# A change to a kernel

A Trainium2 kernel in raw Bass. Each change is traced through the code before it is run; then its result is given, and at the end why.

## The inputs

From the reference program:

~~~python
kernel_name = 'mk_conv_attn_hybrid_d2_conv_nchw512_r2_e1adaa'
~~~

The reference program's inputs, by name, type and shape:

~~~text
x: float32 [4, 256, 32, 32]
L0_conv_wk: float32 [128, 256]
L0_conv_bk: float32 [128]
L0_conv_wv: float32 [128, 256]
L0_conv_bv: float32 [128]
L0_conv_wq: float32 [128, 256]
L0_conv_bq: float32 [128]
L0_conv_wwg: float32 [128, 128]
L0_conv_bn1_g: float32 [128]
L0_conv_bn1_b: float32 [128]
L0_conv_bn1_m: float32 [128]
L0_conv_bn1_v: float32 [128]
L0_conv_wout: float32 [256, 128]
L0_conv_bout: float32 [256]
L0_conv_bn2_g: float32 [256]
L0_conv_bn2_b: float32 [256]
L0_conv_bn2_m: float32 [256]
L0_conv_bn2_v: float32 [256]
L1_attn_w_qkv: float32 [256, 768]
L1_attn_w_out: float32 [256, 256]
L1_attn_b_out: float32 [256]
L1_ffn_Wr: float32 [256, 8]
L1_ffn_W1: float32 [8, 256, 1024]
L1_ffn_b1: float32 [8, 1024]
L1_ffn_W2: float32 [8, 1024, 256]
L1_ffn_b2: float32 [8, 256]
~~~

## The kernel

This version passes the check below. Parts that the changes do not touch are left out, as marked.

~~~python
from contextlib import ExitStack
import concourse.bass as bass
from concourse import mybir
F32 = mybir.dt.float32
F16 = mybir.dt.float16
I32 = mybir.dt.int32
ALU = mybir.AluOpType
ACT = mybir.ActivationFunctionType
X_AXIS = mybir.AxisListType.X
P = 128
B, C, N = 4, 256, 1024
CC = C // P
NT = N // P
HALF = 512
# ... lines 15 to 19 left out
E, HID = 8, 1024
HC = HID // P
TT = 256
TILES = (2 * B * N) // TT + E - 1
REGION = B * N + TT
TABLE = TILES + 1
# ... lines 26 to 32 left out
MAX_AT = [[((st >= 4), int(st < 4 or st >= 12), (st - (4 if 4 <= st < 12 else 12)) % 16 * 2 + n)
           for n in range(2)] for st in range(16)]
ROW_AT = (4, 12)
PROJECT_AT, STATS_AT, SD_AT, RSTD_AT, NORM_AT, HIGH_AT = (0, 4, 7, 8), (6, 13), 13, 14, (14, 15, 16, 17), (16, 18)
TURN_AT, LOGIT_AT, PICK_AT, GATE_AT, RANK_AT = (18, 20, 22, 23), 24, (24, 26, 28, 29), 30, 30
ROW_USES = 48 + 1
# ... lines 39 to 48 stand in the diff
    def sem(name):
        return ctx.enter_context(nc.semaphore(name))
    def scratch(name, shape, dt):
        return nc.dram_tensor(name, shape, dt, kind="Internal").ap()
    q_hi_d, q_lo_d = scratch("q_hi_d", (B * C, N), F16), scratch("q_lo_d", (B * C, N), F16)
    k_hi_d, k_lo_d = scratch("k_hi_d", (B * C, N), F16), scratch("k_lo_d", (B * C, N), F16)
# ... lines 55 to 62 stand in the diff
            return ctx.enter_context(nc.sbuf_tensor(name, shape, dt))
        WB = sb("WB", [P, E, WE], F16)
        WORK = sb("WORK", [P, 17664], F32)
        PP = [ctx.enter_context(nc.psum_tensor(f"PP{i}", [P, 2 * HALF], F32)) for i in range(4)]
        identf = sb("identf", [P, P], F32)
        ident16 = sb("ident16", [P, P], F16)
        below16 = sb("below16", [P, P], F16)
        ones16 = sb("ones16", [P, P], F16)
        onesf = sb("onesf", [P, D], F32)
        wr16 = sb("wr16", [P, CC, 2, E], F16)
        b1c = sb("b1c", [P, E, HC], F32)
        vec = sb("vec", [P, 32], F32)
        small = sb("small", [P, 8, 8], F32)
        bst = sb("bst", [P, NT, 6], F32)
        mv = sb("mv", [P, NT, 2], F32)
        nmax = sb("nmax", [P, NT], F32)
        rsum = sb("rsum", [P, NT], F32)
        rinv = sb("rinv", [P, NT], F32)
        mxp = sb("mxp", [P, 16, 2], F32)
        mx = sb("mx", [P, 2, 16], F32)
# ... lines 83 to 91 stand in the diff
        cum16 = sb("cum16", [P, NT + 1, E], F16)
        pick16 = sb("pick16", [P, NT, E], F16)
        rt = sb("rt", [P, 7, NT, E], F32)
        rs = sb("rs", [P, 6, NT], F32)
        def word_view(a, n):
            return WORK[:, a:a + n]
        o = [0]
        def take(n):
            o[0] += n
            assert o[0] <= 17664
            return word_view(o[0] - n, n)
        X = take(2048).rearrange("p (c n) -> p c n", c=CC)
        QV = take(2048)
        q_sb, v_sb = QV[:, 0:N], QV[:, N:2 * N]
        kT = take(1024)
        PA = take(3072)
        prob = [PA[:, i * N:(i + 1) * N] for i in range(3)]
        y1 = PA[:, 0:N]
        lnT = PA[:, 0:2048].rearrange("p (c n) -> p c n", c=CC)
        tok = take(2048).rearrange("p (t c) -> p t c", t=NT)
        VT = tok
        QS = take(2048)
        ln = QS.rearrange("p (t c) -> p t c", t=NT)
        qs = QS.bitcast(F16).rearrange("p (u s n) -> p u s n", u=2, s=2)
        stage = take(2048).rearrange("p (u n) -> p u n", u=2)
        kTs = take(384).rearrange("p (u o) -> p u o", u=3)
        wqkv_sb = take(1536).rearrange("p (c n) -> p c n", c=CC)
        wqT = take(256).rearrange("p (c n) -> p c n", c=CC)
        wvT = take(256).rearrange("p (c n) -> p c n", c=CC)
        kwT = take(256).rearrange("p (c n) -> p c n", c=CC)
        woT = take(256).rearrange("p (c n) -> p c n", c=CC)
        kb = take(128)
        bob = take(256)
# ... lines 125 to 131 left out
        QP = take(4096).bitcast(F16).rearrange("p (u f h n) -> p u f h n", u=2, f=2, h=GH)
        VV = [take(1024).rearrange("p (j d) -> p j d", j=NT)]
        KP = [None, take(2048).bitcast(F16).rearrange(stacked, h=GH)]
        OS = take(2048).rearrange("p (g n) -> p g n", g=GROUPS)
        t1 = take(2048).rearrange("p (t c) -> p t c", t=NT)
        VV.append(take(1024).rearrange("p (j d) -> p j d", j=NT))
# ... lines 138 to 156 stand in the diff
        thr = TB[:, 32:48]
        seq, seqc = TB[:, 48:88], TB[:, 88:128]
# ... lines 159 to 173 stand in the diff
        ob = [take(1024).rearrange("p (c n) -> p c n", c=CC) for _ in range(2)]
        def parity(before):
            return before % 2 if isinstance(before, int) else ROW_USES - TAIL_USES
        def shared_bank(k):
            return PP[3][:, (k % 2) * HALF:(k % 2 + 1) * HALF]
        def hidden_bank(k):
            return PP[k // 2 % 2][:, (k % 2) * HALF:(k % 2) * HALF + TT]
        def turned_bank(u):
            return PP[3][:, u * HALF:(u + 1) * HALF].bitcast(F16)
        S = {}
        def s(name):
            if name not in S:
                S[name] = sem(name)
            return S[name]
        for name in ("ld_w ld_x0 ld_x1 x_used pool_const pe_prep dve_prep act_prep mv_prep "
                     "q_made v_made k_made q_kept v_kept k_kept sc_made max_kept exp_kept ks_kept "
                     "av_made y1_kept cv_made cv_kept x1_kept tk_made tk_kept_a tk_kept_v stat_kept "
                     "sd_kept ln_kept lnT_made lnT_kept_a lnT_kept_v qk_made qhi_kept qlo_kept vt_made "
                     "vt_kept_a vt_kept_v res0_kept st_res0 st_v st_q0 st_q1 "
                     "ld_stage0 ld_stage1 scaled split_hi split_lo st_last wts_split "
                     "ld_g0 ld_g1 sum_kept rin_kept rstd_kept ld_nm00 ld_nm01 ld_nm10 ld_nm11 st_made e_kept pv_made nrm_kept "
                     "c_made c_kept nm_kept nmT_made nmr_kept ld_wo ld_res0 pr_made stat1_kept "
# ... lines 196 to 203 stand in the diff
        BO, G2, BB2, M2, V2, S2, BE2 = (10 + 2 * i for i in range(7))
        @block.sync
        def _(sp):
            for name in PLACES.split():
                sp.sem_inc(s(name), FREE)
            col = lambda a: a.rearrange("(p o) -> p o", o=1)
            n_w = 0
            for dst, src in ((wq_raw, wq), (wv_raw, wv), (wk_raw, wk),
# ... lines 212 to 214 left out
                             (bob, b_out.rearrange("(o c) -> o c", o=1).broadcast_to((P, C))),
# ... lines 216 to 228 left out
            def load_x(n, c):
                sp.dma_start(X[:, c], xv[bass.ds(n, 1), :, c, :].rearrange("o p n -> p (o n)"))\
                  .then_inc(s(f"ld_x{c}"), 16)
            def load_q(b, g, par):
                for r, src in enumerate((q_hi_d, q_hi_d, q_lo_d)):
                    part = src[bass.ds(b * C + g * P, P), :].rearrange("(h d) (f n) -> d h f n", d=D, f=2)
# ... lines 235 to 237 left out
            def load_k(b, g, par):
                for r, src in enumerate((k_hi_d, k_lo_d, k_hi_d)):
                    part = src[bass.ds(b * C + g * P, P), :].rearrange("(h d) n -> d h n", d=D)
                    sp.dma_start(KP[par][r * D:(r + 1) * D], part).then_inc(s(f"ld_g{par}"), 16)
            def load_v(b, g, par):
                sp.dma_start(VV[par], v_d[bass.ds(b * N, N), g * P:(g + 1) * P]
# ... lines 244 to 248 left out
            def tokens(b, last):
# ... lines 250 to 253 left out
                else:
                    sp.wait_ge(s("x_used"), 2 * B)
                    for name, n in (("st_v", 16), ("st_q0", 64), ("st_q1", 64)):
# ... lines 257 to 260 left out
                sp.dma_start(res0_d[bass.ds(b * N, N), :].rearrange("(t p) c -> p t c", p=P), tok)\
                  .then_inc(s("st_res0"), 16)
                for u in range(4):
                    sp.wait_ge(s("qlo_kept"), FREE + b * 4 + (u + 1))
                    for k in range(2):
                        dst = qk_d[u // 2][k][bass.ds(b * C + (u % 2) * P, P), :]
# ... lines 267 to 272 left out
                sp.dma_start(v_d[bass.ds(b * N, N), :].rearrange("(t p) c -> p t c", p=P), VT)\
# ... lines 274 to 276 left out
            with sp.Fori(0, B - 1) as b:
# ... lines 278 to 280 left out
            sp.wait_ge(s("st_q0"), FREE + 64 * B)
            sp.wait_ge(s("st_q1"), FREE + 64 * B)
# ... lines 283 to 289 left out
            def store_res1(tail, n):
                sp.wait_ge(s("ln1_kept"), n * 4)
                sp.dma_start(res1_d[bass.ds(tail * N, N), :].rearrange("(t p) c -> p t c", p=P), t1)\
                  .then_inc(s("st_res1"), 16)
            def attend(b, first):
                for g in range(GROUPS):
# ... lines 296 to 298 left out
                    else:
# ... lines 300 to 303 left out
                        sp.sem_inc(s("t1_free"), 1)
                        sp.dma_start(t1, res0_d[bass.ds(b * N, N), :].rearrange("(t p) c -> p t c", p=P))\
# ... lines 306 to 310 left out
            with sp.Fori(1, B) as b:
# ... lines 312 to 315 left out
            sp.dma_start(b2b, b2.rearrange("(o e) c -> o e c", o=1).broadcast_to((P, E, C)))\
# ... lines 317 to 328 left out
            for e in range(E):
                r = sp.value_load(zrow[0:1, e:e + 1], min_val=0, max_val=E * REGION - TT)
                sp.dma_start(list_d[bass.ds(r, TT), :].rearrange("(a p) c -> p a c", p=P), zero)\
                  .then_inc(s("st_zero"), 16)
            sp.wait_ge(s("st_zero"), 16 * E)
# ... lines 334 to 359 stand in the diff
                for f in range(2):
                    sp.wait_ge(s("f_out"), FREE + b * 2 + (f + 1))
                    sp.dma_start(ov[bass.ds(b, 1), :, :, f * HALF:(f + 1) * HALF]
                                 .rearrange("o p c n -> p (o c) n"), ob[f]).then_inc(s(f"st_out{f}"), 16)
            sp.wait_ge(s("st_out0"), FREE + 16 * B)
            sp.wait_ge(s("st_out1"), FREE + 16 * B)
        @block.gpsimd
        def _(pool):
            def one_where(m, op, base):
                pool.affine_select(out=m[:, :], in_=m[:, :], compare_op=op, fill=1.0, base=base,
                                   pattern=[[-1, P]], channel_multiplier=1)
# ... lines 371 to 373 left out
            pool.memset(onesf[:, :], 1.0)
            pool.drain()
            one_where(identf, ALU.not_equal, 0)
            one_where(ident16, ALU.not_equal, 0)
            one_where(below16, ALU.is_ge, 0)
# ... lines 379 to 384 stand in the diff
            for e in [E - 2, E - 1] + list(range(E - 2)):
                for c in range(CC):
                    parts.append((e, w1[e].rearrange("(c p) n -> p c n", p=P)[:, c, :], c * HID, CC * HID))
                for c in range(2):
                    src = w2[e].rearrange("(k p) n -> p k n", p=P)[:, c * 4:c * 4 + 4, :]
                    parts.append((e, src, 2 * CC * HID + c * HID, HC * C))
# ... lines 391 to 397 left out
            for i, (e, _, at, gap) in enumerate(parts):
# ... lines 399 to 406 left out
            def normalise(g, f, n):
                out_at = OS[:, g, f * HALF:(f + 1) * HALF]
                pool.wait_ge(s("rin_kept"), n + 1)
                pool.tensor_tensor(out_at, out_at, rin, ALU.mult).then_inc(s("nrm_kept"), 1)
            def tail_low(n):
                for part in range(2):
                    here = slice(part * NT // 2, (part + 1) * NT // 2)
                    pool.wait_ge(s("hi_kept"), n * 2 + (part - 1))
                    pool.tensor_tensor(rows[:, here, 1, :], ln32[:, here], rows[:, here, 0, :], ALU.subtract)\
                        .then_inc(s("rows_kept"), 1)
# ... lines 417 to 427 stand in the diff
            normalise(0, 0, 0)
            normalise(0, 1, 1)
            normalise(1, 0, 2)
            with pool.Fori(1, B) as b:
# ... lines 432 to 436 left out
                scatter(b)
                scattered(b)
            normalise(1, 1, B * 4 - 1)
            for k in range(B * N // TT):
# ... lines 441 to 466 stand in the diff
            act.activation(vec[:, 24:27], vec[:, 24:27], ACT.Sqrt).then_inc(s("act_prep"), 1)
            act.wait_ge(s("dve_prep"), 2)
            def keep_q(n):
                act.wait_ge(s("q_made"), n + 1)
# ... lines 471 to 474 left out
            def split_weights(b, i):
# ... lines 476 to 479 left out
                hi = WB[:, bass.ds(e, 1), at:at + HID].rearrange("p o n -> p (o n)")
                act.activation(hi, w, ACT.Copy, scale=WSCALE)
                act.activation(w, w, ACT.Copy, scale=WSCALE).then_inc(s("split_hi"), 1)
            def tokens(b, last):
# ... lines 484 to 508 left out
                for u in range(4):
# ... lines 510 to 512 left out
                    act.activation(qs[:, u % 2, 0], PP[(u + 2) % 4][:, :], ACT.Copy,
                                   scale=C ** -0.5 if u < 2 else 1.0).then_inc(s("qhi_kept"), 1)
# ... lines 515 to 522 left out
            with act.Fori(0, B - 1) as b:
# ... lines 524 to 535 left out
            def tail_high(part, n):
                act.wait_ge(s("ln1_kept"), n * 4 + (2 * part - 2))
                if part == 0:
                    act.wait_ge(s("listed"), n)
                here = slice(part * NT // 2, (part + 1) * NT // 2)
                act.activation(rows[:, here, 0, :], ln32[:, here], ACT.Copy).then_inc(s("hi_kept"), 1)
            def keep_sums(g, f, n):
                act.wait_ge(s("pv_made"), n * 8 + (FREE + 8))
                act.wait_ge(s("nrm_kept"), FREE + n)
                act.activation(OS[:, g, f * HALF:(f + 1) * HALF], PP[2][:, 0:HALF], ACT.Copy)
                act.activation(rin, PP[2][:, HALF:2 * HALF], ACT.Copy).then_inc(s("sum_kept"), 1)
# ... lines 547 to 569 left out
            with act.Fori(1, B) as b:
# ... lines 571 to 579 left out
            def gelus(t, u, at):
                e = act.value_load(tile_e[0:1, at], min_val=0, max_val=E - 1)
                for k in range(HC):
                    act.wait_ge(s("h_made"), t * HC + (k + 1))
                    act.activation(hid[u][:, k], hidden_bank(k), ACT.Gelu,
                                   bias=b1c[:, bass.ds(e, 1), k], scale=1.0 / WSCALE)\
                       .then_inc(s("h_kept"), 1)
            gelus(0, 0, slice(0, 1))
            with act.Fori(0, (TILES - 1) // 2) as i:
                for u in (1, 0):
                    act.wait_ge(s("hs_kept"), FREE + i * 8 + (0 if u else 4))
                    gelus(i * 2 + (1 if u else 2), u, bass.ds(i * 2 + (1 if u else 2), 1))
            with act.Fori(0, B) as b:
                for f in range(2):
                    act.wait_ge(s("fT_made"), FREE + b * 2 + (f + 1))
                    act.wait_ge(s(f"st_out{f}"), FREE + b * 16)
                    act.activation(ob[f], PP[f][:, :].rearrange("p (c n) -> p c n", c=CC), ACT.Copy)\
                       .then_inc(s("f_out"), 1)
        @block.tensor
        def _(pe):
            def product(dst, pairs, sem_name=None):
                for n, (lhsT, rhs) in enumerate(pairs):
# ... lines 602 to 606 left out
            for c in range(CC):
                cols = slice(c * P, (c + 1) * P)
# ... lines 609 to 618 left out
            def halves(dst, w, src, sem_name):
                for h in range(2):
                    n = slice(h * HALF, (h + 1) * HALF)
                    product(dst[:, n], [(w(c), src[:, c, n]) for c in range(CC)],
                            sem_name if h else None)
            def project_x(n, first):
                for c in range(CC):
                    pe.wait_ge(s(f"ld_x{c}"), n * 16 + 16)
                    for dst, w, name in ((PP[0], wqT, "q_made"), (PP[1], wvT, "v_made")):
                        for h in range(2):
                            here = slice(h * HALF, (h + 1) * HALF)
                            mm = pe.matmul(dst[:, here], w[:, c], X[:, c, here],
# ... lines 631 to 635 left out
                for t in range(NT):
                    at = slice(t * P, (t + 1) * P)
                    product(PP[2][:, at], [(X[:, c, at], kwT[:, c]) for c in range(CC)],
                            "k_made" if t == NT - 1 else None)
            def tokens(b, last):
                def scores(i):
# ... lines 642 to 651 left out
                    for h in range(2):
                        product(PP[i % 3][:, h * HALF:(h + 1) * HALF],
                                [(v_sb[:, i * P:(i + 1) * P], q_sb[:, h * HALF:(h + 1) * HALF])],
                                "sc_made" if h else None)
                def weigh(i):
# ... lines 657 to 660 left out
                    for h in range(2):
                        mm = pe.matmul(PP[3][:, h * HALF:(h + 1) * HALF], kTs[:, i % 3],
                                       prob[i % 3][:, h * HALF:(h + 1) * HALF],
# ... lines 664 to 676 left out
                for c in range(CC):
# ... lines 678 to 684 left out
                    pe.sem_inc(s("x_used"), 1)
# ... lines 686 to 718 left out
            def max_half(n, k, f, par, before):
                h, i = n // 4, n % 4
                pe.matmul(next_bank(before), QP[0:QK_ROWS, par, f, h, i * P:(i + 1) * P],
                          KP[par][0:QK_ROWS, h, k * HALF:(k + 1) * HALF],
# ... lines 723 to 727 left out
            def tail_project(c, before, n):
                bank = next_bank(before)
                pe.wait_ge(s("nrm_kept"), FREE + n * 4 - (1 if c < 2 else 0))
                for t in range(2):
                    tok_at = slice((2 * c + t) * P, (2 * c + t + 1) * P)
                    product(bank[:, t * C:(t + 1) * C], [(OS[:, k, tok_at], wo_sb[:, k]) for k in range(CC)],
                            "c_made" if t else None)
            def tail_turn(c, before, n):
                bank = next_bank(before).bitcast(F16)
                pe.wait_ge(s("rows_kept"), n * 2 - (1 if c < 2 else 0))
                for t in range(2):
                    for q in range(4):
                        mm = pe.transpose(bank[:, (4 * t + q) * P:(4 * t + q + 1) * P],
                                          rows[:, 2 * c + t, q // 2, (q % 2) * P:(q % 2 + 1) * P], ident16[:, :])
# ... lines 742 to 755 left out
            def attend(b, first):
                before = ROW_USES if first else b * (2 * GROUP_USES + TAIL_USES) + (ROW_USES - TAIL_USES)
                uses[0] = 0
                def weigh_heads(g, st):
                    par, f, j = g % 2, st // 8, st % 8
                    pe.wait_ge(s("e_kept"), b * 64 + (g * 32 + st * 2 + 2))
                    if j == 0:
                        pe.wait_ge(s("sum_kept"), b * 4 + (FREE + g * 2 + f))
                    for h in range(GH):
                        pe.matmul(PP[2][h * D:(h + 1) * D, 0:HALF], VV[par][:, j, h * D:(h + 1) * D],
                                  PR[:, st % 2, h], start=(j == 0), stop=(j == 7))
                def sum_heads(st):
                    for h in range(GH):
                        mm = pe.matmul(PP[2][h * D:(h + 1) * D, HALF:2 * HALF], onesf[:, :],
                                       PR[:, st % 2, h], start=(st % 8 == 0), stop=(st % 8 == 7))
                    mm.then_inc(s("pv_made"), 1)
                for g in range(GROUPS):
                    for st in range(16):
# ... lines 774 to 778 left out
                        more, mf, _ = MAX_AT[st][0]
                        mg = (g + more) % 2
                        halves = [(n, k) for _, _, n in MAX_AT[st] for k in range(2)]
                        for pr in range(2):
                            if not (first and g + st == 0):
                                pe.wait_ge(s("e_kept"), b * 64 + (g * 32 + st * 2 + pr - 1))
                            for h in (2 * pr, 2 * pr + 1):
                                mm = pe.matmul(PP[pr][:, (h % 2) * HALF:(h % 2 + 1) * HALF],
# ... lines 787 to 821 left out
            pe.wait_ge(s("kone_kept"), 2)
            attend(0, True)
            with pe.Fori(1, B) as b:
                attend(b, False)
            pe.wait_ge(s("e_kept"), B * 64)
            for lhsT, at in ((VV[1][:, 7], 0), (None, HALF)):
                for h in range(GH):
                    mm = pe.matmul(PP[2][h * D:(h + 1) * D, at:at + HALF],
                                   onesf[:, :] if lhsT is None else lhsT[:, h * D:(h + 1) * D],
# ... lines 831 to 844 left out
            def expert(at):
                return pe.value_load(tile_e[0:1, at], min_val=0, max_val=E - 1)
            def weights(e, off, n):
                return WB[:, bass.ds(e, 1), off:off + n].rearrange("p o n -> p (o n)")
            def turn(t, u, n_load):
# ... lines 850 to 852 left out
                for q in range(4):
                    for a in range(2):
                        at = q * TT + a * P
                        mm = pe.transpose(turned_bank(u)[:, at:at + P],
                                          xs[u][:, a, q // 2, (q % 2) * P:(q % 2 + 1) * P], ident16[:, :])
# ... lines 858 to 867 left out
            def second(t, u, e):
                pe.wait_ge(s("hs_kept"), FREE + t * 4 + 4)
                for a in range(2):
                    product(PP[2][:, u * HALF + a * C:u * HALF + (a + 1) * C],
                            [(hs[u][:, d, k, a * P:(a + 1) * P], weights(e, 2 * CC * HID + (w * HC + k) * C, C))
                             for w, d in MEET for k in range(HC)], "y_made" if a else None)
            turn(0, 0, 16)
            first(0, 0, expert(slice(0, 1)))
            turn(1, 1, 16)
            with pe.Fori(0, (TILES - 1) // 2) as i:
                e0 = expert(bass.ds(i * 2, 1))
                e1 = expert(bass.ds(i * 2 + 1, 1))
                e2 = expert(bass.ds(i * 2 + 2, 1))
                first(i * 2 + 1, 1, e1)
                turn(i * 2 + 2, 0, i * 16 + 32)
                pe.wait_ge(s("y_kept"), FREE + i * 2)
                second(i * 2, 0, e0)
                first(i * 2 + 2, 0, e2)
                turn(i * 2 + 3, 1, i * 16 + 32)
                pe.wait_ge(s("y_kept"), FREE + i * 2)
                second(i * 2 + 1, 1, e1)
            pe.wait_ge(s("y_kept"), FREE + TILES - 2)
            second(TILES - 1, 0, expert(slice(TILES - 1, TILES)))
            with pe.Fori(0, B) as b:
                for f in range(2):
                    pe.wait_ge(s("f_kept"), FREE + b * 2 + (f + 1))
                    pe.wait_ge(s("f_out"), FREE + b * 2)
                    for c in range(CC):
                        for t in range(4):
                            mm = pe.transpose(PP[f][:, c * HALF + t * P:c * HALF + (t + 1) * P],
                                              tf[f][:, t, c * P:(c + 1) * P], identf[:, :])
                    mm.then_inc(s("fT_made"), 1)
        @block.vector
        def _(dve):
            def per_tile(a):
                return a.unsqueeze(2).broadcast_to((P, a.shape[1], E))
            def per_expert(a, n):
                return a.unsqueeze(1).broadcast_to((P, n, E))
            dve.wait_ge(s("pe_prep"), 1)
            dve.wait_ge(s("ld_w"), 16 * LOADS)
# ... lines 908 to 914 stand in the diff
            dve.tensor_scalar(wr16[:, :, 0, :], wr_raw, WSCALE, None, ALU.mult)
            dve.memset(cum16[:, 0, :], 0.0)
            dve.drain()
            dve.scalar_tensor_tensor(out=wr16[:, :, 1, :], in0=wr_raw, scalar=WSCALE, in1=wr16[:, :, 0, :],
                                     op0=ALU.mult, op1=ALU.subtract).then_inc(s("dve_prep"), 1)
# ... lines 920 to 922 left out
            dve.tensor_tensor(vec[:, S1:S1 + 1], vec[:, 27:28], vec[:, G1:G1 + 1], ALU.mult)
            dve.tensor_tensor(vec[:, S2:S2 + 2], vec[:, 28:30], vec[:, G2:G2 + 2], ALU.mult)
            dve.tensor_tensor(vec[:, BO:BO + 2], vec[:, BO:BO + 2], vec[:, M2:M2 + 2], ALU.subtract)
            dve.drain()
            dve.tensor_tensor(vec[:, M1:M1 + 1], vec[:, M1:M1 + 1], vec[:, S1:S1 + 1], ALU.mult)
            dve.tensor_tensor(vec[:, BO:BO + 2], vec[:, BO:BO + 2], vec[:, S2:S2 + 2], ALU.mult)
            dve.drain()
            dve.tensor_tensor(vec[:, BE1:BE1 + 1], vec[:, BB1:BB1 + 1], vec[:, M1:M1 + 1], ALU.subtract)
            dve.tensor_tensor(vec[:, BE2:BE2 + 2], vec[:, BO:BO + 2], vec[:, BB2:BB2 + 2], ALU.add)
# ... lines 932 to 935 left out
            dve.sem_inc(s("dve_prep"), 1)
# ... lines 937 to 941 left out
            def deviations(out_sem):
# ... lines 943 to 945 left out
                dve.tensor_scalar(small[:, 1], mv[:, :, 1], EPS, None, ALU.add).then_inc(s(out_sem), 1)
# ... lines 947 to 953 left out
            def keep_k(n):
                dve.wait_ge(s("k_made"), n + 1)
                dve.tensor_tensor(kT.rearrange("p (t o) -> p t o", t=NT), PP[2][:, :]
                                  .rearrange("p (t o) -> p t o", t=NT),
                                  kb.unsqueeze(1).broadcast_to((P, NT, P)), ALU.add).then_inc(s("k_kept"), 1)
            def tokens(b, last):
                def scale_keys(i):
# ... lines 961 to 965 left out
                    dve.tensor_scalar(kTs[:, i % 3], kT[:, i * P:(i + 1) * P], rinv[:, i:i + 1], None,
                                      ALU.mult).then_inc(s("ks_kept"), 1)
                for i in range(NT):
                    dve.wait_ge(s("sc_made"), b * NT + (i + 1))
                    dve.tensor_reduce(nmax[:, i:i + 1], PP[i % 3][:, :], X_AXIS, ALU.max, negate=True)\
# ... lines 971 to 975 left out
                for h in range(2):
                    n = slice(h * HALF, (h + 1) * HALF)
                    dve.tensor_scalar(y1[:, n], PP[3][:, n], vec[:, S1:S1 + 1], vec[:, BE1:BE1 + 1],
                                      ALU.mult, ALU.add).then_inc(s("y1_kept"), 1)
                for c in range(CC):
                    dve.wait_ge(s("cv_made"), b * 2 + (c + 1))
                    dve.scalar_tensor_tensor(out=X[:, c], in0=PP[c][:, :], scalar=vec[:, S2 + c:S2 + c + 1],
                                             in1=X[:, c], op0=ALU.mult, op1=ALU.add).then_inc(s("cv_kept"), 1)
# ... lines 984 to 993 left out
                dve.wait_ge(s("st_q0"), FREE + b * 64)
                dve.wait_ge(s("st_q1"), FREE + b * 64)
                for t in range(NT):
                    dve.tensor_scalar(ln[:, t], tok[:, t], mv[:, t, 0:1], small[:, 3, t:t + 1],
                                      ALU.subtract, ALU.mult).then_inc(s("ln_kept"), 1)
# ... lines 999 to 1003 left out
                dve.tensor_tensor(tok, tok, bob.unsqueeze(1).broadcast_to((P, NT, C)), ALU.add)\
                   .then_inc(s("res0_kept"), 1)
                for u in range(4):
                    dve.wait_ge(s("qhi_kept"), FREE + b * 4 + (u + 1))
                    dve.scalar_tensor_tensor(out=qs[:, u % 2, 1], in0=PP[(u + 2) % 4][:, :],
                                             scalar=C ** -0.5 if u < 2 else 1.0, in1=qs[:, u % 2, 0],
                                             op0=ALU.mult, op1=ALU.subtract).then_inc(s("qlo_kept"), 1)
# ... lines 1011 to 1015 left out
            with dve.Fori(0, B - 1) as b:
                tokens(b, False)
            tokens(B - 1, True)
            for name, n in (("st_v", 16), ("st_q0", 64), ("st_q1", 64), ("st_res0", 16)):
                dve.wait_ge(s(name), FREE + n * B)
            dve.wait_ge(s("split_lo"), 32)
            for par in range(2):
                dve.memset(KP[par][QK_ROWS:QK_ROWS + 1], MSCALE).then_inc(s("kone_kept"), 1)
# ... lines 1024 to 1029 left out
            def reduce_half(n, k, before):
                dve.tensor_reduce(mxp[:, n, k:k + 1], bank_made(before), X_AXIS, ALU.max)\
                   .then_inc(s("c_kept"), 1)
            def join_halves(f):
                dve.drain()
                dve.tensor_reduce(mx[:, f], mxp[:, :, :], X_AXIS, ALU.max, negate=True)
                dve.drain()
                dve.tensor_scalar(mx[:, f], mx[:, f], 1.0 / MSCALE, None, ALU.mult).then_inc(s("nm_kept"), 1)
            def keep_row(before, moved, n):
# ... lines 1039 to 1043 left out
                dve.sem_inc(s("nmr_kept"), 1)
            logit, oh1, oh2, val, rest, rk, tmp = [rt[:, i] for i in range(7)]
            def tail_project(c, before, n):
# ... lines 1047 to 1049 left out
                dve.tensor_tensor(t1[:, 2 * c:2 * c + 2], bank.rearrange("p (t c) -> p t c", t=2),
                                  t1[:, 2 * c:2 * c + 2], ALU.add).then_inc(s("c_kept"), 1)
            def tail_rstd(n):
# ... lines 1053 to 1055 left out
                dve.scalar_tensor_tensor(out=small[:, 4], in0=mv[:, :, 0], scalar=-1.0, in1=small[:, 3],
                                         op0=ALU.mult, op1=ALU.mult).then_inc(s("rstd_kept"), 1)
            def tail_turn(c, before):
                dve.tensor_copy(lnr[:, 2 * c:2 * c + 2], bank_made(before).bitcast(F16)
                                .rearrange("p (t s n) -> p t s n", t=2, s=4)).then_inc(s("c_kept"), 1)
            def tail_logits(before):
# ... lines 1062 to 1064 left out
                dve.tensor_tensor(logit, bank[:, :, 0], tmp, ALU.add).then_inc(s("c_kept"), 1)
            def largest(src, top):
                dve.drain()
                dve.tensor_reduce(top, src, X_AXIS, ALU.max)
# ... lines 1069 to 1071 left out
                dve.tensor_tensor(val, val, per_expert(w8[:, :], NT), ALU.mult)
            def mark(one_hot):
                dve.drain()
                dve.tensor_reduce(rs[:, 3], val, X_AXIS, ALU.max)
                dve.drain()
                dve.tensor_tensor(one_hot, per_expert(w8[:, :], NT), per_tile(rs[:, 3]), ALU.is_equal)
                dve.drain()
            def tail_pick(part):
                if part == 0:
                    largest(logit, rs[:, 0])
                elif part == 1:
                    mark(oh1)
                    dve.scalar_tensor_tensor(out=rest, in0=oh1, scalar=-BIG, in1=logit, op0=ALU.mult, op1=ALU.add)
                elif part == 2:
                    largest(rest, rs[:, 1])
                else:
                    mark(oh2)
                    dve.tensor_tensor(rs[:, 2], rs[:, 1], rs[:, 0], ALU.subtract)
                    dve.tensor_tensor(pick16[:, :, :], oh1, oh2, ALU.add)
                    dve.drain()
                    for t in range(NT):
                        dve.tensor_tensor(cum16[:, t + 1], cum16[:, t], pick16[:, t], ALU.add)
                        dve.drain()
# ... lines 1095 to 1102 stand in the diff
                dve.reciprocal(rs[:, 4], rs[:, 3])
                dve.drain()
                dve.tensor_copy(gate1[:, here], rs[:, 4])
                dve.tensor_tensor(gate2[:, here], rs[:, 4], rs[:, 2], ALU.mult)
                bank = bank_made(before)
                dve.tensor_copy(rk, bank[:, 0:NT * E].rearrange("p (t e) -> p t e", e=E)).then_inc(s("c_kept"), 1)
# ... lines 1109 to 1115 stand in the diff
                dve.drain()
                dve.tensor_reduce(rs[:, 0], tmp, X_AXIS, ALU.add)
# ... lines 1118 to 1123 stand in the diff
                if part == 0:
                    dve.wait_ge(s("sum_kept"), FREE + (n + 1))
                here = slice(part * P, (part + 1) * P)
                op = dve.reciprocal(rin[:, here], rin[:, here])
                if part == 3:
                    op.then_inc(s("rin_kept"), 1)
            def attend(b, first):
                before = ROW_USES if first else b * (2 * GROUP_USES + TAIL_USES) + (ROW_USES - TAIL_USES)
                uses[0] = 0
                for g in range(GROUPS):
                    for st in range(16):
                        f, j = st // 8, st % 8
                        halves = [(n, k) for _, _, n in MAX_AT[st] for k in range(2)]
# ... lines 1137 to 1169 left out
            with dve.Fori(1, B) as b:
# ... lines 1171 to 1187 left out
            dve.sem_inc(s("phase_b"), 1)
# ... lines 1189 to 1192 left out
            dve.tensor_copy(seqc, seq.bitcast(I32))
            dve.drain()
            over = cmp[:, 0:B * N // TT]
            dve.tensor_tensor(over, per_expert(cnt, B * N // TT), per_tile(thr), ALU.is_gt)
            dve.tensor_tensor(zrowf, cnt, ebase[:, :], ALU.add)
            dve.drain()
            dve.tensor_reduce(lists, over.rearrange("p k e -> p e k"), X_AXIS, ALU.add)
            dve.tensor_copy(zrow, zrowf)
            dve.drain()
            dve.tensor_tensor_scan(incl, one8, lists, 0.0, ALU.mult, ALU.add)
            dve.drain()
            dve.tensor_tensor(start, incl, lists, ALU.subtract)
            dve.tensor_scalar(seq, incl[:, E - 1:E].broadcast_to((P, TABLE)), -1.0, None, ALU.add)
# ... lines 1206 to 1208 left out
            dve.tensor_tensor(cmp, per_expert(incl, TABLE), per_tile(seqc), ALU.is_le)
            dve.drain()
            dve.tensor_reduce(te, cmp, X_AXIS, ALU.add)
            dve.drain()
            dve.tensor_tensor(cmp, cmp, per_expert(lists, TABLE), ALU.mult)
            dve.drain()
            dve.tensor_reduce(tk, cmp, X_AXIS, ALU.add)
# ... lines 1216 to 1218 left out
            dve.drain()
            dve.tensor_scalar(tk, tk, float(TT), None, ALU.mult)
            dve.drain()
            dve.scalar_tensor_tensor(out=tk, in0=te, scalar=float(REGION), in1=tk, op0=ALU.mult, op1=ALU.add)
            dve.drain()
# ... lines 1224 to 1241 stand in the diff
            def split_hidden(t, u):
                for j in range(HC // 2):
                    dve.wait_ge(s("h_kept"), t * HC + (2 * j + 2))
                    k = slice(2 * j, 2 * j + 2)
                    dve.tensor_copy(hs[u][:, 0, k], hid[u][:, k])
# ... lines 1247 to 1256 stand in the diff
                    op0=ALU.mult, op1=ALU.add).then_inc(s("y_kept"), 1)
# ... lines 1258 to 1284 stand in the diff
                            last = dve.scalar_tensor_tensor(
                                out=tf[f][:, t], in0=yg[f][:, k, t], scalar=rs[:, k, 4 * f + t:4 * f + t + 1],
                                in1=tf[f][:, t], op0=ALU.mult, op1=ALU.add)
                        if k == 0:
                            dve.drain()
                    last.then_inc(s("f_kept"), 1)
# ... lines 1291 to 1297 left out
def kernel(**inputs):
# ... lines 1299 to 1308 left out
    for i, (shape, dtype) in enumerate(_OUTS):
# ... lines 1310 to 1314 left out
~~~

## The check

Each version is built for the chip and then run in the instruction-level simulator with its race detector on. The run must end, and the outputs must be finite and agree with the reference within bounds. A version can fail by a data race, a semaphore race, a deadlock, NaN or inf, wrong values, a read of memory that it has not written, or a refusal by the build. The simulator fills memory that was never written with NaN and refuses most reads of bytes that still belong to an earlier tile. The race detector takes semaphore waits and drains, with what follows from them, as order. Queue order serves between TensorE's matmuls and transposes, except in the row-tile case below; on another engine it does not order a compute instruction's write after an earlier compute instruction's read, whatever the distance. It also counts as data races, when nothing orders them, two engines on one PSUM bank and 32-partition quadrant, reads included; two matmuls from different row tiles of one tiling mode into one bank and quadrant; and two Pool instructions in which different Q7 cores both read or both write the same 16 partitions, the cores being counted from each operand's start partition. A wait on an engine's compute instruction covers its earlier compute instructions. Most reads of SBUF or PSUM bytes last written under another tensor's name are refused, padding included.

## Change 1, to the kernel above

~~~diff
--- before.py
+++ after.py
@@ -39,10 +39,11 @@
 INVERT_AT = (1, 2, 3, 5)
 GROUP_USES = 2 * (32 + 1)
 TAIL_USES = 4 + 4 + 2
+ROW = 2 * C + 4
 FREE = 1
 PLACES = ("tk_made st_res1 pv_made fT_made st_v st_res0 rT_kept_v listed "
           "hs_kept st_out0 st_out1 f_kept qhi_kept qlo_kept vt_kept_a vt_kept_v idx_kept "
-          "nrm_kept sum_kept y_kept f_out st_q0 st_q1 y_made st_y0 st_y1")
+          "nrm_kept sum_kept y_kept f_out st_q0 st_q1 y_made y_out")
 def hybrid_block(nc, x, wk, bk, wv, bv, wq, bq, wwg, bn1_g, bn1_b, bn1_m, bn1_v, wout, bout,
                  bn2_g, bn2_b, bn2_m, bn2_v, w_qkv, w_out, b_out, wr, w1, b1, w2, b2, out):
     ctx = ExitStack()
@@ -55,8 +56,8 @@
     v_d = scratch("v_d", (B * N, C), F32)
     res0_d = scratch("res0_d", (B * N, C), F32)
     res1_d = scratch("res1_d", (B * N, C), F32)
-    list_d = scratch("list_d", (E * REGION, 2 * C), F16)
-    y_d = scratch("y_d", (TILES * TT, C), F32)
+    list_d = scratch("list_d", (E * REGION, ROW), F16)
+    y_d = scratch("y_d", (2 * B * N + TT, C), F32)
     late_d = scratch("late_d", (P, 2 * WE), F16)
     with ctx:
         def sb(name, shape, dt):
@@ -83,9 +84,11 @@
         nmr = sb("nmr", [16, P], F16)
         w8 = sb("w8", [P, E], F32)
         ebase = sb("ebase", [P, E], F32)
-        pick1 = sb("pick1", [P, B * NT, E], F32)
-        pick2 = sb("pick2", [P, B * NT, E], F32)
-        rank = sb("rank", [P, B * NT, E], F32)
+        toki = sb("toki", [P, B * NT, 2], I32)
+        tokf = sb("tokf", [P, B * NT, 2], F32)
+        tok16 = sb("tok16", [P, B * NT, 2], F16)
+        placef = sb("placef", [P, 2, 2], F32)
+        place = sb("place", [P, 2, 2], I32)
         gate1 = sb("gate1", [P, B * NT], F32)
         gate2 = sb("gate2", [P, B * NT], F32)
         idx = sb("idx", [P, 2, NT], I32)
@@ -138,19 +141,27 @@
         KP[0] = take(2048).bitcast(F16).rearrange(stacked, h=GH)
         rin = take(512)
         wo_sb = take(512).rearrange("p (c n) -> p c n", c=CC)
-        rows = take(2048).bitcast(F16).rearrange("p (t s c) -> p t s c", t=NT, s=2)
+        ROWS = take(NT * ROW // 2)
+        whole_rows = ROWS.bitcast(F16).rearrange("p (t n) -> p t n", t=NT)
+        rows = whole_rows[:, :, 0:2 * C].rearrange("p t (s c) -> p t s c", s=2)
+        row_place = whole_rows[:, :, 2 * C:ROW]
         LATEW = WB[:, E - 2:E, :].rearrange("p e n -> p (e n)")
         PR = WB[:, E - 1].bitcast(F32).rearrange("p (u h n) -> p u h n", u=2, h=GH)
         ln32 = WB[:, E - 2, 0:4096].bitcast(F32).rearrange("p (t c) -> p t c", t=NT)
         lnr = WB[:, E - 2, 4096:8192].rearrange("p (t s n) -> p t s n", t=NT, s=4)
         o[0] = 0
-        xs = [take(512).bitcast(F16).rearrange("p (a s c) -> p a s c", a=2, s=2) for _ in range(2)]
+        XS = [take(ROW) for _ in range(2)]
+        whole_xs = [a.bitcast(F16).rearrange("p (a n) -> p a n", a=2) for a in XS]
+        xs = [a[:, :, 0:2 * C].rearrange("p a (s c) -> p a s c", s=2) for a in whole_xs]
+        xs_place = [a[:, :, 2 * C:ROW] for a in whole_xs]
         xT = [take(512).bitcast(F16).rearrange("p (s n) -> p s n", s=4) for _ in range(2)]
         hid = [take(2048).rearrange("p (k n) -> p k n", k=HC) for _ in range(2)]
         hs = [take(2048).bitcast(F16).rearrange("p (s k n) -> p s k n", s=2, k=HC) for _ in range(2)]
         ysb = [take(512).rearrange("p (a c) -> p a c", a=2) for _ in range(2)]
         b2b = take(2048).rearrange("p (e c) -> p e c", e=E)
-        zero = take(512).bitcast(F16).rearrange("p (a c) -> p a c", a=2)
+        ZERO = take(ROW)
+        zero = ZERO.bitcast(F16).rearrange("p (a n) -> p a n", a=2)
+        zero_place = zero[:, :, 2 * C:ROW]
         TB = take(1408)
         cnt, lists = TB[:, 0:8], TB[:, 8:16]
         incl, start = TB[:, 16:24], TB[:, 24:32]
@@ -159,15 +170,10 @@
         te, tk = TB[:, 128:168], TB[:, 168:208]
         one8 = TB[:, 208:216]
         cmp = TB[:, 256:256 + TABLE * E].rearrange("p (s e) -> p s e", s=TABLE)
-        big = TB[:, 640:640 + 256].rearrange("p (t e) -> p t e", e=E)
-        big2 = TB[:, 896:896 + 256].rearrange("p (t e) -> p t e", e=E)
         tile_e = TB[:, 1152:1152 + TABLE].bitcast(I32)
         tile_row = TB[:, 1192:1192 + TABLE].bitcast(I32)
         zrow = TB[:, 1232:1240].bitcast(I32)
         zrowf = TB[:, 1240:1248]
-        slot = TB[:, 1248:1312].bitcast(I32).rearrange("p (k t) -> p k t", k=2)
-        slotf = TB[:, 1312:1376].rearrange("p (k t) -> p k t", k=2)
-        slot_now = TB[:, 1376:1392].bitcast(I32).rearrange("p (k t) -> p k t", k=2)
         o[0] = 0
         yg = [take(2048).rearrange("p (k t c) -> p k t c", k=2, t=4) for _ in range(2)]
         tf = [take(1024).rearrange("p (t c) -> p t c", t=4) for _ in range(2)]
@@ -196,8 +202,8 @@
                      "sd1_kept ln1_kept hi_kept rows_kept rT_made rT_kept_a rT_kept_v lg_made pick_kept "
                      "gexp_kept rk_made idx_kept st_list st_res1 phase_b cnt_made table_kept zero_kept "
                      "ld_last ld_b2 st_zero ld_xs0 ld_xs1 xT_made xT_kept h_made h_kept hs_kept "
-                     "y_made y_kept st_y0 st_y1 slot_kept idx_now ld_y0 ld_y1 ld_t0 ld_t1 f_kept "
-                     "fT_made f_out st_out0 st_out1 kone_kept scatter_on gather_on listed t1_free").split():
+                     "y_made y_kept st_y0 st_y1 places_kept y_out tile_on ld_y0 ld_y1 ld_t0 ld_t1 f_kept "
+                     "fT_made f_out st_out0 st_out1 kone_kept scatter_on second_on listed t1_free").split():
             s(name)
         block = ctx.enter_context(nc.Block())
         BQ, BV, BK, G1, BB1, M1, V1, S1, BE1 = range(9)
@@ -334,26 +340,23 @@
             sp.wait_ge(s("st_list"), 16 * 2 * NT * B)
             def load_rows(t, u, n_before):
                 r = sp.value_load(tile_row[0:1, t], min_val=0, max_val=E * REGION - TT)
-                sp.dma_start(xs[u], list_d[bass.ds(r, TT), :].rearrange("(a p) (s c) -> p a s c", p=P, s=2))\
+                sp.dma_start(whole_xs[u], list_d[bass.ds(r, TT), :].rearrange("(a p) n -> p a n", p=P))\
                   .then_inc(s(f"ld_xs{u}"), 16)
             load_rows(slice(0, 1), 0, 0)
             load_rows(slice(1, 2), 1, 0)
             with sp.Fori(0, (TILES - 1) // 2) as i:
                 for u in range(2):
                     sp.wait_ge(s("xT_made"), i * 2 + (u + 1))
-                    if u == 0:
-                        load_rows(bass.ds(i * 2 + 2, 1), u, None)
-                    else:
-                        load_rows(bass.ds(i * 2 + 3, 1), u, None)
-                    sp.wait_ge(s("y_kept"), FREE + i * 2 + (u + 1))
-                    sp.dma_start(y_d[bass.ds(i * (2 * TT) + u * TT, TT), :]
-                                 .rearrange("(a p) c -> p a c", p=P), ysb[u]).then_inc(s(f"st_y{u}"), 16)
-            sp.wait_ge(s("y_kept"), FREE + TILES)
-            sp.dma_start(y_d[(TILES - 1) * TT:TILES * TT, :].rearrange("(a p) c -> p a c", p=P), ysb[0])\
-              .then_inc(s("st_y0"), 16)
+                    sp.wait_ge(s("places_kept"), i * 2 + (u + 1))
+                    load_rows(bass.ds(i * 2 + (u + 2), 1), u, None)
             ov = out.rearrange("b (c p) h w -> b p c (h w)", p=P)
+            sp.wait_ge(s("y_out"), FREE + TILES)
             with sp.Fori(0, B) as b:
                 for f in range(2):
+                    sp.wait_ge(s("f_kept"), FREE + b * 2)
+                    for k in range(2):
+                        sp.dma_start(yg[f][:, k], y_d[bass.ds(b * N + (k * B * N + f * HALF), HALF), :]
+                                     .rearrange("(t p) c -> p t c", p=P)).then_inc(s(f"ld_y{f}"), 16)
                     sp.wait_ge(s("fT_made"), FREE + b * 2)
                     sp.dma_start(tf[f], res1_d[bass.ds(b * N + f * HALF, HALF), :]
                                  .rearrange("(t p) c -> p t c", p=P)).then_inc(s(f"ld_t{f}"), 16)
@@ -379,6 +382,8 @@
             for e in range(E):
                 pool.memset(w8[:, e:e + 1], float(E - e))
                 pool.memset(ebase[:, e:e + 1], float(REGION * e))
+            pool.iota(toki[:, :, 0], pattern=[[0, B * NT]], base=0, channel_multiplier=1)
+            pool.iota(toki[:, :, 1], pattern=[[P, B * NT]], base=0, channel_multiplier=0)
             pool.drain()
             pool.sem_inc(s("pool_const"), 1)
             parts = []
@@ -417,11 +422,18 @@
             def scatter(n):
                 pool.wait_ge(s("idx_kept"), FREE + n)
                 pool.sem_inc(s("scatter_on"), 1)
-                for t in range(NT):
-                    for k in range(2):
+                for k in range(2):
+                    if k:
+                        pool.wait_ge(s("st_list"), n * (16 * 2 * NT) - 16 * NT)
+                        pool.sem_inc(s("second_on"), 1)
+                    else:
+                        pool.memset(row_place[:, :, 3:4], 0.0)
+                    pool.memset(row_place[:, :, 2:3], float(k * B * N))
+                    pool.drain()
+                    for t in range(NT):
                         pool.indirect_dma_start(
                             list_d[:, :], bass.IndirectOffsetOnAxis(ap=idx[:, k, t:t + 1], axis=0),
-                            rows[:, t].rearrange("p s c -> p (s c)"), None).then_inc(s("st_list"), 16)
+                            whole_rows[:, t], None).then_inc(s("st_list"), 16)
             def scattered(n):
                 pool.wait_ge(s("st_list"), n * (16 * 2 * NT))
                 pool.sem_inc(s("listed"), 1)
@@ -441,26 +453,29 @@
                 pool.memset(thr[:, k:k + 1], float(TT * k))
             pool.iota(seq.bitcast(I32), pattern=[[1, TABLE]], base=0, channel_multiplier=0)
             pool.memset(one8, 1.0)
-            pool.memset(zero, 0.0)
+            pool.memset(ZERO, 0.0)
+            pool.drain()
+            pool.tensor_copy(zero_place[:, :, 0:1], tok16[:, 0:TT // P, 0:1])
+            for a in range(TT // P):
+                pool.memset(zero_place[:, a, 1:2], float(2 * B * N + a * P))
             pool.drain()
             pool.sem_inc(s("zero_kept"), 1)
             tail_low(B)
             scatter(B)
             scattered(B)
-            pool.wait_ge(s("slot_kept"), 1)
-            pool.wait_ge(s("st_y0"), FREE + 16 * ((TILES + 1) // 2))
-            pool.wait_ge(s("st_y1"), FREE + 16 * (TILES // 2))
-            with pool.Fori(0, B) as b:
-                pool.wait_ge(s("idx_now"), b + 1)
-                for f in range(2):
-                    pool.wait_ge(s("f_kept"), FREE + b * 2)
-                    pool.sem_inc(s("gather_on"), 1)
-                    for t in range(4):
-                        for k in range(2):
-                            pool.indirect_dma_start(
-                                yg[f][:, k, t], None, y_d[:, :],
-                                bass.IndirectOffsetOnAxis(ap=slot_now[:, k, 4 * f + t:4 * f + t + 1], axis=0))\
-                                .then_inc(s(f"ld_y{f}"), 16)
+            def store_output(t, u, n):
+                pool.wait_ge(s("y_kept"), FREE + t + 1)
+                pool.sem_inc(s("tile_on"), 1)
+                for a in range(2):
+                    pool.indirect_dma_start(
+                        y_d[:, :], bass.IndirectOffsetOnAxis(ap=place[:, u, a:a + 1], axis=0),
+                        ysb[u][:, a], None).then_inc(s(f"st_y{u}"), 16)
+                pool.wait_ge(s(f"st_y{u}"), n)
+                pool.sem_inc(s("y_out"), 1)
+            with pool.Fori(0, (TILES - 1) // 2) as i:
+                for u in range(2):
+                    store_output(i * 2 + u, u, i * 32 + 32)
+            store_output(TILES - 1, 0, 32 * ((TILES + 1) // 2))
         @block.scalar
         def _(act):
             act.wait_ge(s("dve_prep"), 1)
@@ -908,7 +923,10 @@
             for dst, at in ((wqT, 0), (wvT, 256), (woT, 512)):
                 dve.tensor_copy(dst, PP[0][:, at:at + 256].rearrange("p (c n) -> p c n", c=CC))
             dve.tensor_copy(b1c[:, :, :], PP[0][:, 896:896 + E * HC].rearrange("p (e k) -> p e k", e=E))
+            dve.tensor_copy(tokf[:, :, :], toki[:, :, :])
             dve.tensor_copy(wwgT, PP[0][:, 768:896])
+            dve.drain()
+            dve.tensor_copy(tok16[:, :, :], tokf[:, :, :])
             dve.tensor_scalar(bkr, identf[:, :], 0.0, vec[:, BK:BK + 1], ALU.mult, ALU.add)
             dve.tensor_scalar(vec[:, 24:25], vec[:, V1:V1 + 1], EPS, None, ALU.add)
             dve.tensor_scalar(vec[:, 25:27], vec[:, V2:V2 + 2], EPS, None, ALU.add)
@@ -1095,8 +1113,6 @@
                     dve.sem_inc(s("pick_kept"), 1)
             def tail_places(before, tail, n):
                 here = bass.ds(tail * NT, NT)
-                dve.tensor_copy(pick1[:, here, :], oh1)
-                dve.tensor_copy(pick2[:, here, :], oh2)
                 dve.wait_ge(s("gexp_kept"), n)
                 dve.tensor_scalar(rs[:, 3], rs[:, 2], 1.0, None, ALU.add)
                 dve.drain()
@@ -1109,7 +1125,6 @@
                 dve.tensor_copy(cum16[:, 0], cum16[:, NT])
                 dve.drain()
                 dve.tensor_tensor(val, rk, per_expert(ebase[:, :], NT), ALU.add)
-                dve.tensor_copy(rank[:, here, :], rk)
                 dve.drain()
                 dve.tensor_tensor(tmp, val, oh1, ALU.mult)
                 dve.tensor_tensor(rest, val, oh2, ALU.mult)
@@ -1118,6 +1133,7 @@
                 dve.tensor_reduce(rs[:, 1], rest, X_AXIS, ALU.add)
                 dve.drain()
                 dve.wait_ge(s("listed"), n)
+                dve.tensor_copy(row_place[:, :, 0:2], tok16[:, here, :])
                 dve.tensor_copy(idx[:, :, :], rs[:, 0:2]).then_inc(s("idx_kept"), 1)
                 dve.drain()
             def invert_sums(part, n):
@@ -1224,18 +1240,6 @@
             dve.tensor_copy(tile_row, tk)
             dve.drain()
             dve.sem_inc(s("table_kept"), 1)
-            dve.tensor_scalar(start, start, float(TT), None, ALU.mult)
-            dve.drain()
-            dve.tensor_tensor(big, rank[:, :, :], per_expert(start, B * NT), ALU.add)
-            dve.drain()
-            for k, pick in enumerate((pick1, pick2)):
-                dve.tensor_tensor(big2, big, pick[:, :, :], ALU.mult)
-                dve.drain()
-                dve.tensor_reduce(slotf[:, k], big2, X_AXIS, ALU.add)
-                dve.drain()
-            dve.tensor_copy(slot, slotf)
-            dve.drain()
-            dve.sem_inc(s("slot_kept"), 1)
             def keep_turned(t, u):
                 dve.wait_ge(s("xT_made"), t + 1)
                 dve.tensor_copy(xT[u].rearrange("p s n -> p (s n)"), turned_bank(u)).then_inc(s("xT_kept"), 1)
@@ -1247,10 +1251,14 @@
                     dve.drain()
                     dve.tensor_tensor(hs[u][:, 1, k], hid[u][:, k], hs[u][:, 0, k], ALU.subtract)\
                        .then_inc(s("hs_kept"), 1)
-            def keep_output(t, u, n_store, e):
+            def keep_places(u):
+                dve.tensor_reduce(placef[:, u], xs_place[u], X_AXIS, ALU.add)\
+                   .then_inc(s("places_kept"), 1)
+            def keep_output(t, u, e):
                 dve.wait_ge(s("y_made"), FREE + t + 1)
-                if n_store is not None:
-                    dve.wait_ge(s(f"st_y{u}"), FREE + n_store)
+                dve.wait_ge(s("y_out"), FREE + t)
+                dve.tensor_copy(place[:, u], placef[:, u])
+                dve.drain()
                 dve.scalar_tensor_tensor(
                     out=ysb[u], in0=PP[2][:, u * HALF:(u + 1) * HALF].rearrange("p (a c) -> p a c", a=2),
                     scalar=1.0 / WSCALE, in1=b2b[:, bass.ds(e, 1), :].broadcast_to((P, 2, C)),
@@ -1258,27 +1266,30 @@
             def expert(at):
                 return dve.value_load(tile_e[0:1, at], min_val=0, max_val=E - 1)
             keep_turned(0, 0)
+            keep_places(0)
             split_hidden(0, 0)
             keep_turned(1, 1)
+            keep_places(1)
             with dve.Fori(0, (TILES - 1) // 2) as i:
                 e0 = expert(bass.ds(i * 2, 1))
                 e1 = expert(bass.ds(i * 2 + 1, 1))
                 dve.wait_ge(s("y_made"), FREE + i * 2)
                 split_hidden(i * 2 + 1, 1)
                 keep_turned(i * 2 + 2, 0)
-                keep_output(i * 2, 0, i * 16, e0)
+                keep_output(i * 2, 0, e0)
+                keep_places(0)
                 dve.wait_ge(s("y_made"), FREE + i * 2 + 1)
                 split_hidden(i * 2 + 2, 0)
                 keep_turned(i * 2 + 3, 1)
-                keep_output(i * 2 + 1, 1, i * 16, e1)
-            keep_output(TILES - 1, 0, 16 * (TILES // 2), expert(slice(TILES - 1, TILES)))
+                keep_output(i * 2 + 1, 1, e1)
+                keep_places(1)
+            keep_output(TILES - 1, 0, expert(slice(TILES - 1, TILES)))
             with dve.Fori(0, B) as b:
-                dve.tensor_copy(slot_now, slot[:, :, bass.ds(b * NT, NT)]).then_inc(s("idx_now"), 1)
                 dve.tensor_copy(rs[:, 0], gate1[:, bass.ds(b * NT, NT)])
                 dve.tensor_copy(rs[:, 1], gate2[:, bass.ds(b * NT, NT)])
                 dve.drain()
                 for f in range(2):
-                    dve.wait_ge(s(f"ld_y{f}"), b * 128 + 128)
+                    dve.wait_ge(s(f"ld_y{f}"), b * 32 + 32)
                     dve.wait_ge(s(f"ld_t{f}"), b * 16 + 16)
                     for k in range(2):
                         for t in range(4):
~~~

### Trace

1. Hunks in order.
 - Constants: ROW = 2·256+4 = 516; `y_out` replaces `st_y0 st_y1` in PLACES.
 - Scratch: `list_d` rows grow to 516 f16; `y_d` becomes 2·4096+256 = 8448 rows.
 - Tensors: `pick1`, `pick2`, `rank` go; `toki`, `tokf`, `tok16`, `placef`, `place` come.
 - WORK: ROWS 2064 words, XS 2×516, ZERO 516; the slot views go.
 - Semaphores: `places_kept`, `y_out`, `tile_on`, `second_on` come.
 - Sync: whole-row loads, a wait on `places_kept`, no y store, plain `yg` loads.
 - Pool: two iotas, scatter ordered by k with memsets of `row_place`, zero-row places, `store_output` in place of the gather.
 - Vector: token copies, `row_place` copy, slot arithmetic removed, `keep_places`, new `keep_output` waits, `ld_y` at 32 per trip.

2. Space. The removed SBUF tensors take 3·32·8·4 = 3072 bytes a partition, the new ones 256+256+128+16+16 = 672, so SBUF use shrinks. WORK in the attention phase: 4096+1024+2048+2048+2048+1024+2048+512+512 = 15360, plus 2064 = 17424, under 17664. Expert phase: 1032+1024+4096+4096+1024+2048+516+1408 = 15244. Both pass the assert.

3. Does the longer ROWS hit a live buffer? Phase A puts `kb` at 17280..17408 and `bob` at 17408..17664. ROWS spans 15360..17424, so it newly covers 16 words of `bob`. The printed reader of `bob` is Vector's `tensor_tensor(tok, tok, bob...)` inside `tokens`. Scalar writes `rows` only after `ln1_kept`, an increment of its own that follows its wait on Vector's `rstd_kept`, issued after all tokens; Pool's writes follow `hi_kept` or `idx_kept`; Vector's own copy into `row_place` follows a `dve.drain()` in `tail_places`, behind its read of `bob`. Ordered.

4. Shifted expert buffers. `ysb` is 10248..11272 and newly touches 8 words of VV[1] (11264..12288). Its first write waits on `y_made`, from PE instructions after the attention's last product. `b2b` (11272..13320) stays within VV[1] and KP[0], as before. ZERO (13320..13836) still lies in KP[0] (12288..14336), and TB covers the same old buffers, 12 words later. The waits at 312-328 that guard Sync's load of `b2b` are left out, but the set of buffers they must guard is unchanged for it; Pool writes ZERO after its wait on `rin_kept` in `normalise(1, 1, B * 4 - 1)`.

5. Token numbers. Who writes `toki` before `tokf` reads it? Pool iotas, then `pool.drain()` and `pool_const`. Vector starts at `pe_prep` and already reads `identf`, made by Pool before the same increment. Between `tokf` and `tok16` stands `dve.drain()`. Values are p ≤ 127 and 128·t ≤ 3968: exact in f16.

6. Scatter. The views: 2064 words are 4128 f16 = 8·516, so `whole_rows` fits. Columns 0..511 are hi/lo, 512..513 come from Vector, 514 and 515 from Pool memsets; every byte a DMA reads is written. The Vector copy follows `wait_ge(s("listed"), n)`; with FREE = 1 this means n−1 scatters landed. Pool waits on `idx_kept`, incremented by the instruction after that copy, so the wait covers it.
 For n=1, k=1 waits `st_list` ≥ 256−128 = 128, exactly the eight k=0 DMAs; n=2: 384; n=4: 896. No later DMA has been issued, so the count cannot be met partially. The Trainium skill's DMA page says only the full count means that data landed, and here the full issued count is waited for. The memset of column 514 thus follows its DMA readers, and a Pool drain precedes the next DMAs. The next sample's memsets follow `scattered`.

7. Zero rows. `pool.memset(ZERO, 0.0)`, drain, column 0 = p, column 1 = 8192+128a, drain, `zero_kept`. 8192 and 8320 are multiples of 8, exact in f16. Columns 2 and 3 stay 0. Destination is 8192+z with z ≤ 255, at most 8447 < 8448. Zero rows start at an expert's count and take distinct z, so a partly filled tile has no repeated index, neither inside one 128-row DMA nor between its two. The DMA page warns that a repeated scatter index loses a writer; none repeats. `tok16` was written by Vector long before `idx_kept`, which Pool has waited on.

8. Destinations of real rows: k·4096 + 128·(8b+t) + p, all of 0..8191 once. The final loads read b·1024 + k·4096 + f·512 with 512 rows, largest 3072+4096+512+511 = 8191. Every row read is written. Surplus tiles depend on the table clamp at 1206-1208, left out. If they repeat a valid tile they rewrite the same values, each after the preceding store has completed.

9. `keep_places`. Input `xs_place[u]` is [P,2,4] f16, output `placef[:, u]` is [P,2] fp32; at most 8447, exact and not low-precision output. The data are in, since `keep_turned` has waited on `xT_made`, which follows the load. Reload: Sync waits `xT_made` and `places_kept` ≥ 2i+u+1. Trip 0 waits 1 and 2 (tiles 0 and 1, kept before the loop), loading tiles 2 and 3; trip 9 waits 19 and 20; trip 18 waits 37 and 38, loading 38 and 39, with TABLE = 40 entries. No load overtakes the reader.

10. Vector hazards on `placef`. `keep_output` reads it, then `dve.drain()`, then the product, then `keep_places` overwrites: write after read ordered. The next read lies beyond a `split_hidden`, which drains. `place` is drained and covered by `y_kept`.

11. Deadlock? Tile t: Vector waits `y_out` ≥ 1+t; Pool waits `y_kept` ≥ 2+t, stores, raises `y_out` to 2+t. For t=0 Sync's initial increment opens Vector. PE `turn(2i+2)` needs places of tile 2i, taken in trip i−1 or before the loop; `turn(2i+3)` needs tile 2i+1, likewise. Vector's `keep_output(2i)` needs `second(2i)`, which PE runs after `turn(2i+2)`. The cycle does not close. Last: t=38 waits `y_out` ≥ 39, and Sync then waits 40.

12. Store counts. `st_y0` starts at 0, since PLACES no longer lists it. Pool waits 32, 64, ..., 608, and last 32·20 = 640; `st_y1` ends at 608. Each wait is the exact total issued. `y_out` ≥ 1+t also frees `ysb` and `place` before they are rewritten.

13. Final loads. Sync writes `yg` (0..4096) over XS, xT and hid after `y_out` ≥ 40. PE's `turn(39)` precedes `second(38)`, hence `y_made`; Vector's `keep_places(1)` precedes the last `keep_output`; both chains reach Pool and Sync. Per trip `f_kept` ≥ 1+2b frees both halves. `ld_y` gains 2·16 = 32: waits 32, 64, 96, 128 match. `tf` and `ob` follow the same chain.

14. Removed `slot_now` copy: does Vector's next write of `rs` lose an order? That copy carried no drain or wait, so nothing between the previous trip's reads of `rs` and its rewrite was removed; what stands after `f_kept` (1291-1297) is left out. The removed drains after `table_kept` guarded only the slot arithmetic; `keep_turned` writes `xT`, which the table code does not touch.

15. Weighing. No fault was found. The riskiest new access is the k=1 memset of `row_place` under in-flight scatters, closed by `pool.wait_ge(s("st_list"), n * (16 * 2 * NT) - 16 * NT)`; next is the reload of `xs`, closed by the `places_kept` wait. The remaining doubt is in the left-out guards and the builder's view of the new strided operands. The forecast is a pass.

Verdict before the run: it passes the check (chance of passing: 84 in 100).

### Result

The version passed the check.

## Why change 1 passed

A near version produced NaN or inf:

~~~text
NonfiniteError: WORK has 8 nonfinite elements, 0.006056201550387597%
~~~

From that version to this one (the hunks that bear on the fault; 8 others are left out):

~~~diff
--- before.py
+++ after.py
@@ -161,5 +162,5 @@
         ZERO = take(ROW)
         zero = ZERO.bitcast(F16).rearrange("p (a n) -> p a n", a=2)
-        zero_place = ZERO.rearrange("p (a n) -> p a n", a=2)[:, :, C:C + 1]
+        zero_place = zero[:, :, 2 * C:ROW]
         TB = take(1408)
         cnt, lists = TB[:, 0:8], TB[:, 8:16]
@@ -452,5 +456,7 @@
             pool.memset(ZERO, 0.0)
             pool.drain()
-            pool.tensor_scalar(zero_place[:, :, 0], tokf[:, 0:TT // P], float(2 * B * N), None, ALU.add)
+            pool.tensor_copy(zero_place[:, :, 0:1], tok16[:, 0:TT // P, 0:1])
+            for a in range(TT // P):
+                pool.memset(zero_place[:, a, 1:2], float(2 * B * N + a * P))
             pool.drain()
             pool.sem_inc(s("zero_kept"), 1)
~~~

The easiest place to break is the number carried in each row, because `list_d` is `F16` and every DMA into or out of it moves `whole_rows`, `zero` or `whole_xs` as f16. The near version put an fp32 number there: `zero_place = ZERO.rearrange(...)[:, :, C:C + 1]`, filled with `tokf` plus `float(2 * B * N)`.

For 8192+z, z from 0 to 255, the fp32 low half is (z mod 64)·1024. Read as f16, its exponent is all ones and its mantissa zero when z mod 32 = 31, so it is an infinity. That happens for 8 values of z. The message's 8 elements at 0.0060562% give 132096 = 128·2·516, the size of `zero`. The message names only WORK, so the access is likely the zero-row store.

The present version keeps the number as finite f16 parts: `tok16` (p, at most 127), and `float(2 * B * N + a * P)`, which is 8192 or 8320. f16 steps by 8 there, so both are exact. `keep_places` adds the four columns into fp32 `placef`, exact up to 8447.

The deciding rule comes from the message and the code: the bytes a DMA moves are checked for finiteness in the access's dtype. Neither version was run on a chip.

The trace in hindsight. The forecast was right. Steps 5, 7 and 9 decided it: each part is exact in f16 and the fp32 sum is at most 8447. They argued exactness; none asked what an fp32 number carried through f16 rows would do, which is the near version's fault. 

Recounted and holding: 3072 and 672 bytes, 17424 and 15244 words, the `st_list` waits 128, 384 and 896, and the store waits 640 and 608.

Steps 4, 8 and 14 leaned partly on left-out lines: the guards before the expert buffers, the table clamp, and what follows `f_kept`. For the simulator, the pass settles those doubts and the build's acceptance of the strided operands. It settles nothing about the chip.

To carry over. When a change packs integers or fp32 numbers into rows that a DMA moves as f16, work out each 16-bit half as an f16 value over the whole range of numbers, and check that split parts are both finite and exact.
